# A change to a kernel

A Trainium2 kernel in raw Bass. Each change is traced through the code before it is run; then its result is given, and at the end why.

## The inputs

The reference program's inputs, by name, type and shape:

~~~text
x: float32 [8, 112, 256]
ctx_1024: float32 [8, 375, 256]
mask_Bx1xSxS2_bk1: bool [8, 1, 112, 375]
g_xattn: float32 [1]
g_ffn: float32 [1]
L0_xattn_Wq: float32 [256, 256]
L0_xattn_bq: float32 [256]
L0_xattn_Wk: float32 [256, 256]
L0_xattn_bk: float32 [256]
L0_xattn_Wv: float32 [256, 256]
L0_xattn_bv: float32 [256]
L0_xattn_Wo: float32 [256, 256]
L0_xattn_bo: float32 [256]
L0_ffn_W1: float32 [256, 64]
L0_ffn_b1: float32 [64]
L0_ffn_W2: float32 [64, 8]
L0_ffn_b2: float32 [8]
L0_ffn_Wa: float32 [8, 256, 1024]
L0_ffn_Wb: float32 [8, 1024, 256]
~~~

## The kernel

This version passes the check below. Parts that the changes do not touch are left out, as marked.

~~~python
from contextlib import ExitStack
import concourse.bass as bass
from concourse import mybir
F32 = mybir.dt.float32
F16 = mybir.dt.float16
BF16 = mybir.dt.bfloat16
U8 = mybir.dt.uint8
U32 = mybir.dt.uint32
ALU = mybir.AluOpType
ACT = mybir.ActivationFunctionType
AX = mybir.AxisListType
B, SQ, D, SK = 8, 112, 256, 375
NH, HD = 16, 16
DT = D // 128
KC = 3
CK = SK // KC
PAIRS = NH // 2
COUPLES = PAIRS // 2
HP = PAIRS // 2
# ... lines 20 to 25 left out
WSCALE = 64.0
CHUNK = 1024
PART = 512
PARTS = 8
# ... lines 30 to 36 stand in the diff
MISC_BANKS, TAIL_BANKS = (4, 6, 7), (6, 7)
def parts_at(b, slot):
# ... lines 39 to 46 left out
def there(b):
    return 0 <= b < B
# ... lines 49 to 62 stand in the diff
    "X2T": lambda i: ("pooled_done", i + 1), "BO": lambda i: ("bo_ready", 1), "MX0": lambda i: ("ms_done", 2 * i + 1),
    "MX1": lambda i: ("ms_done", 2 * i + 2), "CX0": lambda i: ("cx0_done", i + 1),
    "CX1": lambda i: ("cx1_done", i + 1), "Q": lambda i: ("qlo_done", i + 1), "OT": lambda i: ("on_done", i + 1),
    "K0": lambda i: ("klo_done", 2 * i + 1), "K1": lambda i: ("klo_done", 2 * i + 2), "ON": lambda i: ("ot_done", i + 1),
    "OP": lambda i: ("yo_done", i + 1), "H": lambda i: ("h_act", i + 1), "L": lambda i: ("lg_done", i + 1),
    "W": lambda i: ("wbc_done", i + 1),
}
class Spare:
# ... lines 71 to 84 left out
    def full(self, name):
        return self.at[name] + 1
# ... lines 87 to 96 left out
class Steps:
    def __init__(self, eng, sem):
        self.eng, self.sem, self.n = eng, sem, 0
    def link(self, ins):
        ins.then_inc(self.sem, 1)
        self.n += 1
        self.eng.wait_ge(self.sem, self.n)
def need(eng, sem, n):
    if n > 0:
        eng.wait_ge(sem, n)
def flamingo_layer(nc, x, ctx, mask, g_xattn, g_ffn, Wq, bq, Wk, bk, Wv, bv, Wo, bo,
                   W1, b1, W2, b2, Wa, Wb, out):
    with ExitStack() as stack:
        def sb(name, shape, dt=F32):
            return stack.enter_context(nc.sbuf_tensor(name, shape, dt))
        def sem(name):
            return stack.enter_context(nc.semaphore(name))
        k_scr = nc.dram_tensor("k_scr", [B, DT, HD, 2, PAIRS, SK], F16).ap()
        q_scr = nc.dram_tensor("q_scr", [B, DT, 2, HD, PAIRS, SQ], F16).ap()
        r_scr = nc.dram_tensor("r_scr", [B, SQ, D], F32).ap()
# ... lines 117 to 124 left out
        bo_r = sb("bo_r", [128, D])
# ... lines 126 to 129 left out
        gates = sb("gates", [128, 2])
        tgate = sb("tgate", [128, 2])
# ... lines 132 to 138 stand in the diff
        ctxT = sb("ctxT", [128, DT, SK])
        k_hl = sb("k_hl", [128, DT, 2, SK], F16)
        q_hl = sb("q_hl", [128, DT, 2, SQ], F16)
        kst = sb("kst", [128, 2, PAIRS * SK], F16)
        qbd = sb("qbd", [128, 2, 2, PAIRS, SQ], F16)
# ... lines 144 to 159 stand in the diff
        mv = sb("mv", [SQ, 2])
        ve = sb("ve", [SQ, 1])
# ... lines 162 to 164 left out
        stat2 = sb("stat2", [SQ, 6])
        mv2 = sb("mv2", [SQ, 2])
        ve2 = sb("ve2", [SQ, 1])
        nm2 = sb("nm2", [SQ, 1])
        rstd2 = sb("rstd2", [SQ, 1])
        nmr2 = sb("nmr2", [SQ, 1])
# ... lines 171 to 188 left out
        kst_flat = kst[:].rearrange("p a f -> p (a f)")
        h_f = kst_flat[0:SQ, 0:2 * FF].bitcast(F32)
        ob = [kst_flat[0:SQ, 2 * FF + 2 * D * i:2 * FF + 2 * D * (i + 1)].bitcast(F32) for i in range(2)]
        rb = [xa[:], kst_flat[0:SQ, 2 * FF + 4 * D:2 * FF + 6 * D].bitcast(F32)]
        hT = stage[:].rearrange("p a f -> p (a f)")[:, 0:FT * SQ].bitcast(F16)
        bank = stack.enter_context(nc.psum_tensor("bank", [128, 8, 512], F32))
        spare = Spare()
        names = ("wk_loaded wq_loaded wv_loaded wo_loaded bk_loaded bq_loaded bv_loaded const_loaded g_loaded "
                 "ident_ready pick_ready zeroed gates_ready wq_scaled wo_scaled bo_ready tfw_done x_loaded ctx_loaded mask_loaded xr_loaded "
                 "k_written0 k_written1 q_written kq_in00 kq_in01 kq_in10 kq_in11 r_written x2_written "
                 "part_loaded0 part_loaded1 part_loaded2 scaled hi_done lo_done "
                 "pe_s1 pe_st pe_pv misc_full dve_max act_exp act_o parts_done ms_done xr_ready "
                 "v_done xt_done pooled_done cx0_done cx1_done qhi_done qlo_done khi_done klo_done on_done ot_done yo_done "
                 "mask_ready ln1_var ln1_rstd xn_done ln2_var ln2_rstd x2_done x2hi_done x2lo_done res_done pool_chain dve_step "
                 "h_act lg_done nmx_done e_done idx_done wdiag_done wbc_done idx_loaded "
                 "g1_done gelu_done ht_full hthi_done htlo_done g2_done y_done r_loaded0 r_loaded1 x2b_loaded0 x2b_loaded1 out_written0 out_written1").split()
        s = {n: sem(n) for n in names}
        k_written = [s["k_written0"], s["k_written1"]]
        kq_in = [[s["kq_in00"], s["kq_in01"]], [s["kq_in10"], s["kq_in11"]]]
        r_loaded = [s["r_loaded0"], s["r_loaded1"]]
        x2b_loaded = [s["x2b_loaded0"], s["x2b_loaded1"]]
        out_written = [s["out_written0"], s["out_written1"]]
        part_loaded = [s["part_loaded%d" % i] for i in range(RING // 2)]
        def tile(b, g, c):
            return (b * COUPLES + g) * KC + c
# ... lines 214 to 217 left out
        def spare_bank(name):
            return bank[:, spare.bank(name), :]
# ... lines 220 to 224 left out
        def full(eng, name):
            eng.wait_ge(s["misc_full"], spare.full(name))
        block = stack.enter_context(nc.Block())
        @block.sync
        def _(sp):
            def load_x(b):
                if there(b):
                    need(sp, s["xt_done"], b)
                    sp.dma_start(xa[:, :], x[b, :, :]).then_inc(s["x_loaded"], 16)
            def load_ctx(b):
# ... lines 235 to 241 stand in the diff
                    sp.dma_start(mask_s[:, :], mask[b, :, :]).then_inc(s["mask_loaded"], 16)
            def write_q(b):
                if there(b):
                    for a in range(2):
                        sp.wait_ge(s["qlo_done" if a else "qhi_done"], b + 1 if a else 2 * b + 2)
                        for t in range(DT):
                            sp.dma_start(q_scr[b, t, a, :, :, :].rearrange("i j f -> j i f"),
                                         q_hl[:, t, a, :]).then_inc(s["q_written"], 16)
            def write_k(b, t):
                if there(b):
                    sp.wait_ge(s["klo_done"], b * 2 + t + 1)
                    sp.dma_start(k_scr[b, t, :, :, :, :].rearrange("i a j f -> j i a f"),
                                 k_hl[:, t, :, :]).then_inc(k_written[t], 16)
            def read_q(b, h):
                if there(b):
                    sp.wait_ge(s["q_written"], b * 64 + 64)
# ... lines 258 to 260 left out
                    for e in range(2):
                        sp.dma_start(qbd[64 * e:64 * e + 64, b % 2, e, HP * h:HP * h + HP, :].rearrange("p j f -> p (j f)"),
                                     bass.AP(q_scr.tensor, (b * DT + e) * (HD * 2 * run) + HP * h * SQ,
                                             [[run, 2 * HD], [0, 2], [1, HP * SQ]])).then_inc(kq_in[b % 2][h], 16)
            def read_k(b, h):
                if there(b):
                    need(sp, s["pe_st"], tile(b - 2, 2 * h + 2, 0))
# ... lines 268 to 284 stand in the diff
                    sp.dma_start(x2_scr[b, :, :], x2T[:].rearrange("p a f -> p (a f)")).then_inc(s["x2_written"], 16)
            def load_r(b):
                sp.wait_ge(s["r_written"], b * 16 + 16)
                sp.dma_start(rb[b % 2], r_scr[b, :, :]).then_inc(r_loaded[b % 2], 16)
            def load_x2(b):
                sp.wait_ge(s["x2_written"], b * 16 + 16)
                sp.dma_start(x2b[:, b % 2, :], x2_scr[b, :, :]).then_inc(x2b_loaded[b % 2], 16)
            def store_index(g):
                sp.wait_ge(s["idx_done"], g + 1)
                b0, n = ROUTES[g]
                sp.dma_start(idx_row[:, b0 * TOPK:(b0 + n) * TOPK], pidx[g][0:n, 0:TOPK]).then_inc(s["idx_loaded"], 16)
            def store_out(b):
                sp.wait_ge(s["y_done"], b + 1)
                sp.dma_start(out[b, :, :], ob[b % 2]).then_inc(out_written[b % 2], 16)
            load_x(0)
            load_ctx(0)
            sp.dma_start(wqkvo[:, 2, :, :], view_w(Wv)).then_inc(s["wv_loaded"], 16)
            for b in range(-2, B):
# ... lines 303 to 318 stand in the diff
                    load_x2(0)
# ... lines 320 to 328 stand in the diff
            store_out(0)
            load_r(2)
            load_x2(2)
            store_r(B - 1)
            store_x2(B - 1)
# ... lines 334 to 340 left out
            for i in range(2):
                sp.wait_ge(out_written[i], 16 * (B // 2))
        @block.gpsimd
        def _(pool):
# ... lines 345 to 358 left out
            def scale_part(k):
                st = stage[:, k % RING, :]
                pool.wait_ge(part_loaded[k % RING // 2], 16 * (k // RING) + 16)
                g.tensor_scalar(st, st, WSCALE, 1.0, ALU.mult, ALU.mult).then_inc(s["scaled"], 1)
            def lo_part(k):
                pool.wait_ge(s["hi_done"], k + 1)
                g.tensor_tensor(part_dst(k, 1), stage[:, k % RING, :], part_dst(k, 0), ALU.subtract).then_inc(s["lo_done"], 1)
            def norm(ve_, nm_, rstd_, nmr_, ready, n, signal):
                pool.wait_ge(ready, n)
                chain.link(g.tensor_tensor(rstd_[:, :], ve_[:, :], half[0:SQ, :], ALU.pow))
                g.tensor_tensor(nmr_[:, :], nm_[:, :], rstd_[:, :], ALU.mult).then_inc(signal, 1)
            def norm1(b):
                if there(b):
                    norm(ve, nm, rstd, nmr, s["ln1_var"], b + 1, s["ln1_rstd"])
            def norm2(b):
                if there(b):
                    norm(ve2, nm2, rstd2, nmr2, s["ln2_var"], b + 1, s["ln2_rstd"])
            def add_bo(b):
# ... lines 377 to 383 stand in the diff
                            base=0, pattern=[[-1, 128]], channel_multiplier=1).then_inc(s["ident_ready"], 1)
            norm1(0)
            for k in range(0, RING, 2):
                load_parts(k)
            pool.wait_ge(s["ident_ready"], 1)
            chain.link(g.tensor_copy(ident_b[:, :], ident[0:SQ, 0:SQ]))
            chain.link(g.memset(one[:, :], 1.0))
            chain.link(g.memset(ms[:].rearrange("p a f -> p (a f)"), 0.0))
# ... lines 392 to 398 stand in the diff
            g.dma_start(bo_r[:, :], bass.AP(bo.tensor, 0, [[0, 128], [1, D]])).then_inc(s["const_loaded"], 16)
            g.dma_start(w1_s[:, :, :], W1.rearrange("(t p) n -> p t n", p=128)).then_inc(s["const_loaded"], 16)
            g.dma_start(w2_s[:, :], W2).then_inc(s["const_loaded"], 16)
            g.dma_start(b1_c[:, :], b1.rearrange("(p o) -> p o", o=1), allow_slow_non_contiguous=True).then_inc(s["const_loaded"], 16)
            g.dma_start(b2_r[:, :], bass.AP(b2.tensor, 0, [[0, B], [1, NZ]])).then_inc(s["const_loaded"], 16)
            for b in range(-2, B):
                for slot in range(4):
# ... lines 406 to 420 stand in the diff
        def _(act):
            a = nc.scalar
# ... lines 423 to 427 left out
            a.dma_start(gates[:, 0:1], bass.AP(g_xattn.tensor, 0, [[0, 128], [1, 1]])).then_inc(s["g_loaded"], 16)
            a.dma_start(gates[:, 1:2], bass.AP(g_ffn.tensor, 0, [[0, 128], [1, 1]])).then_inc(s["g_loaded"], 16)
            a.dma_start(wqkvo[:, 3, :, :], view_w(Wo)).then_inc(s["wo_loaded"], 16)
            def exp_tile(b, g, c):
                if there(b):
# ... lines 433 to 435 left out
                    a.activation(pT[:, t % PRING, :], bank[0:CK, ST_BANKS[t % len(ST_BANKS)], 0:QUAD], ACT.Exp).then_inc(s["act_exp"], 1)
            def o_copy(b):
                if there(b):
                    act.wait_ge(s["pe_pv"], b * COUPLES + COUPLES)
                    if b > 0:
                        full(act, ("OT", b - 1))
                    a.activation(o_sb[:, :], bank[:, O_BANK, 0:QUAD], ACT.Copy).then_inc(s["act_o"], 1)
            def xt_copy(b):
                if there(b):
                    name = ("XT", b)
                    full(act, name)
                    a.activation(tT[:, :], spare_bank(name)[:, 0:DT * SQ], ACT.Copy).then_inc(s["xt_done"], 1)
            def ot_copy(b):
                if there(b):
                    name = ("ON", b)
                    full(act, name)
                    a.activation(tT[:, :], spare_bank(name)[:, 0:DT * SQ], ACT.Copy).then_inc(s["ot_done"], 1)
            def x2_hi(b):
                if there(b):
                    name = ("X2T", b)
                    full(act, name)
                    need(act, s["x2_written"], b * 16)
                    a.activation(x2T[:, 0, :], spare_bank(name)[:, 0:DT * SQ], ACT.Copy).then_inc(s["x2hi_done"], 1)
            def mask_bias(b):
                if there(b):
                    act.wait_ge(s["mask_loaded"], b * 16 + 16)
                    need(act, s["dve_max"], s1_no(b - 1, 0, 0))
                    need(act, s["pe_st"], tile(b - 1, 0, 0))
                    a.activation(maskb[:, b % 2, 0:SK], mask_s[:, :], ACT.Copy, scale=MASKED).then_inc(s["mask_ready"], 1)
            def normed(b):
                if there(b):
                    act.wait_ge(s["ln1_rstd"], b + 1)
                    a.activation(xa[:, :], xa[:, :], ACT.Identity, bias=nmr[:, :], scale=rstd[:, :]).then_inc(s["xn_done"], 1)
# ... lines 469 to 476 stand in the diff
                    full(act, name)
                    c, n = ((0, 2), (2, 1))[half_]
                    at = (b % 2) * (KC * NH * VC) + c * (NH * VC)
                    a.activation(bass.AP(vp, at, [[2 * KC * NH * VC, CK], [VC, n * NH], [1, HD]]),
                                 spare_bank(name)[0:CK, 0:n * D].rearrange("p (h i) -> p h i", i=HD), ACT.Copy).then_inc(s["v_done"], 1)
            def tanh_gates():
                act.wait_ge(s["g_loaded"], 32)
                a.activation(tgate[:, :], gates[:, :], ACT.Tanh).then_inc(s["gates_ready"], 1)
                act.wait_ge(s["gates_ready"], 1)
                act.wait_ge(s["wo_loaded"], 16)
                wo = wqkvo[:, 3, :, :].rearrange("p t n -> p (t n)")
                a.activation(wo, wo, ACT.Copy, scale=tgate[:, 0:1]).then_inc(s["wo_scaled"], 1)
            def max_copy(b, h):
                if there(b):
# ... lines 491 to 497 stand in the diff
                    full(act, name)
                    a.activation(ctxT[:, 0, :], spare_bank(name)[:, 0:SK], ACT.Copy).then_inc(s["cx0_done"], 1)
            def q_hi(b):
                if there(b):
                    name = ("Q", b)
                    full(act, name)
                    need(act, s["q_written"], b * 64)
                    for t in range(DT):
                        a.activation(q_hl[:, t, 0, :], spare_bank(name)[:, t * SQ:(t + 1) * SQ], ACT.Identity,
                                     bias=bq_c[:, t:t + 1]).then_inc(s["qhi_done"], 1)
            def k_hi(b, t):
                if there(b):
# ... lines 510 to 512 left out
                    a.activation(k_hl[:, t, 0, :], spare_bank(name)[:, 0:SK], ACT.Identity, bias=bk_c[:, t:t + 1]).then_inc(s["khi_done"], 1)
            def w_hi(k):
                if 0 <= k < NPART:
                    act.wait_ge(s["scaled"], k + 1)
                    a.activation(part_dst(k, 0), stage[:, k % RING, :], ACT.Copy).then_inc(s["hi_done"], 1)
            def route_hidden(g):
                n = ROUTES[g][1]
                act.wait_ge(s["const_loaded"], 80)
                full(act, ("H", g))
                a.activation(h_s[:, 0:n], spare_bank(("H", g))[0:RH, 0:n], ACT.Tanh, bias=b1_c[:, :], scale=1.0 / SQ).then_inc(s["h_act"], 1)
            def route_exp(g):
                n = ROUTES[g][1]
                act.wait_ge(s["nmx_done"], g + 1)
                a.activation(ez[0:n, :], lg[0:n, :], ACT.Exp, bias=nmx[0:n, :], accum_out=zs[0:n, :]).then_inc(s["e_done"], 1)
# ... lines 527 to 529 left out
            a.activation(wq, wq, ACT.Copy, scale=HD ** -0.5).then_inc(s["wq_scaled"], 1)
            for b in range(-2, B):
# ... lines 532 to 535 left out
                exp_tile(b, 0, 2)
                mask_bias(n)
# ... lines 538 to 548 stand in the diff
                if b == -2:
                    act.wait_ge(s["bq_loaded"], 16)
                    a.activation(bq_c[:, :], bq_c[:, :], ACT.Copy, scale=HD ** -0.5).then_inc(s["wq_scaled"], 1)
                    act.wait_ge(s["wq_scaled"], 2)
                    act.wait_ge(s["bk_loaded"], 16)
                q_hi(m)
                k_hi(m, 0)
                k_hi(m, 1)
# ... lines 557 to 581 stand in the diff
                a.activation(h_f[:, hf * 512:(hf + 1) * 512], bank[0:SQ, hf, :], ACT.Gelu_apprx_tanh,
                             scale=1.0 / WSCALE).then_inc(s["gelu_done"], 1)
            def ht_hi(u, hf):
                if hf == 0:
                    act.wait_ge(s["wbc_done"], 1 if u // TOPK < ROUTES[1][0] else 2)
                act.wait_ge(s["ht_full"], u * 2 + hf + 1)
                need(act, s["g2_done"], u)
# ... lines 589 to 594 stand in the diff
            for u in range(B * TOPK):
                for hf in range(2):
# ... lines 597 to 612 left out
        def _(dve):
            v = nc.vector
            st = Steps(dve, s["dve_step"])
            def row_max(b, p):
                if there(b):
                    if p == 0:
                        dve.wait_ge(s["mask_ready"], b + 1)
                    for e in range(2):
                        dve.wait_ge(s["pe_s1"], s1_no(b, p, e) + 1)
                        v.tensor_tensor_reduce(out=bank[0:SQ, e, 0:SK], in0=bank[0:SQ, e, 0:SK], in1=maskb[:, b % 2, 0:SK],
                                               scale=-1.0, scalar=3.0e38, op0=ALU.add, op1=ALU.min,
# ... lines 624 to 635 stand in the diff
                st.link(v.tensor_scalar(nm_[:, :], mv_[:, 0:1], -1.0, None, ALU.mult))
                v.tensor_scalar(ve_[:, :], mv_[:, 1:2], EPS, None, ALU.add).then_inc(ready, 1)
            def ln1_stats(b):
                if there(b):
                    dve.wait_ge(s["x_loaded"], b * 16 + 16)
                    layernorm_stats(xa[:, :], stat, mv, ve, nm, s["ln1_var"])
            def cx_copy(b):
                if there(b):
                    name = ("CX1", b)
                    full(dve, name)
                    v.tensor_copy(ctxT[:, 1, :], spare_bank(name)[:, 0:SK]).then_inc(s["cx1_done"], 1)
            def k_lo(b, t):
                if there(b):
                    dve.wait_ge(s["khi_done"], b * 2 + t + 1)
                    v.scalar_tensor_tensor(out=k_hl[:, t, 1, :], in0=spare_bank(("K%d" % t, b))[:, 0:SK], scalar=bk_c[:, t:t + 1],
                                           in1=k_hl[:, t, 0, :], op0=ALU.add, op1=ALU.subtract).then_inc(s["klo_done"], 1)
            def q_lo(b):
                if there(b):
                    name = ("Q", b)
                    dve.wait_ge(s["qhi_done"], 2 * b + 2)
                    for t in range(DT):
                        ins = v.scalar_tensor_tensor(out=q_hl[:, t, 1, :], in0=spare_bank(name)[:, t * SQ:(t + 1) * SQ], scalar=bq_c[:, t:t + 1],
                                                     in1=q_hl[:, t, 0, :], op0=ALU.add, op1=ALU.subtract)
                    ins.then_inc(s["qlo_done"], 1)
            def o_rows(b):
                if there(b):
                    name = ("OT", b)
                    full(dve, name)
                    src = spare_bank(name)[0:SQ, :].rearrange("q (p e i) -> q p e i", e=2, i=32)
                    st.link(v.reciprocal(rinv[:, :].rearrange("q (p e o) -> q p e o", e=2, o=1), src[:, :, :, HD:HD + 1]))
                    v.tensor_tensor(bass.AP(rows, 0, [[D, SQ], [HD, PAIRS], [D // 2, 2], [1, HD]]), src[:, :, :, 0:HD],
                                    bass.AP(rinv, 0, [[NH, SQ], [2, PAIRS], [1, 2], [0, HD]]), ALU.mult).then_inc(s["on_done"], 1)
            def residual(b):
                if there(b):
# ... lines 670 to 682 stand in the diff
                    dve.wait_ge(s["x2hi_done"], b + 1)
                    src = spare_bank(("X2T", b))[:, 0:DT * SQ]
                    v.tensor_tensor(x2T[:, 1, :], src, x2T[:, 0, :], ALU.subtract).then_inc(s["x2lo_done"], 1)
                    v.tensor_reduce(pooled[:, :, b:b + 1], src.rearrange("p (t f) -> p t f", t=DT), AX.X,
                                    ALU.add).then_inc(s["pooled_done"], 1)
            def route_logits(g):
                n = ROUTES[g][1]
                full(dve, ("L", g))
                v.tensor_tensor(lg[0:n, :], spare_bank(("L", g))[0:n, 0:NZ], b2_r[0:n, :], ALU.add).then_inc(s["lg_done"], 1)
                dve.wait_ge(s["lg_done"], g + 1)
                st.link(v.max(top[0:n, :], lg[0:n, :]))
                v.tensor_scalar(nmx[0:n, :], top[0:n, 0:1], -1.0, None, ALU.mult).then_inc(s["nmx_done"], 1)
            def route_top(g):
                n = ROUTES[g][1]
                dve.wait_ge(s["e_done"], g + 1)
                st.link(v.reciprocal(zr[0:n, :], zs[0:n, :]))
                st.link(v.tensor_scalar(pz[0:n, :], ez[0:n, :], zr[0:n, :], None, ALU.mult))
                st.link(v.max(ptop[0:n, :], pz[0:n, :]))
                v.max_index(pidx[g][0:n, :], ptop[0:n, :], pz[0:n, :]).then_inc(s["idx_done"], 1)
                st.link(v.tensor_reduce(ts[0:n, :], ptop[0:n, 0:TOPK], AX.X, ALU.add))
                st.link(v.reciprocal(tr[0:n, :], ts[0:n, :]))
                st.link(v.tensor_scalar(wz[0:n, :], ptop[0:n, 0:TOPK], tr[0:n, :], None, ALU.mult))
                v.tensor_tensor(wdiag[0:n, 0:n, :], bass.AP(wz, 0, [[TOPK, n], [0, n], [1, TOPK]]),
                                bass.AP(ident, 0, [[128, n], [1, n], [0, TOPK]]), ALU.mult).then_inc(s["wdiag_done"], 1)
            def route_shares(g):
                b0, n = ROUTES[g]
                full(dve, ("W", g))
                v.tensor_copy(wbc[:, b0 * TOPK:(b0 + n) * TOPK], spare_bank(("W", g))[:, 0:n * TOPK]).then_inc(s["wbc_done"], 1)
# ... lines 711 to 727 stand in the diff
                    dve.wait_ge(s["wq_scaled"], 2)
                q_lo(m)
                o_rows(o)
# ... lines 731 to 743 stand in the diff
                if b == -1:
                    dve.wait_ge(s["const_loaded"], 80)
                    dve.wait_ge(s["gates_ready"], 1)
                    full(dve, ("BO", 0))
                    v.scalar_tensor_tensor(out=bo_r[0:SQ, :], in0=bo_r[0:SQ, :], scalar=tgate[0:SQ, 0:1], in1=spare_bank(("BO", 0))[0:SQ, 0:D],
# ... lines 749 to 756 stand in the diff
                b, k = u // TOPK, u % TOPK
                if k == 0:
                    dve.wait_ge(s["wbc_done"], 1 if b < ROUTES[1][0] else 2)
                for hf in range(2):
                    dve.wait_ge(s["hthi_done"], u * 2 + hf + 1)
                    v.scalar_tensor_tensor(out=hT[:, FT * SQ + hf * 448:FT * SQ + hf * 448 + 448], in0=bank[:, 2 + hf, 0:448],
# ... lines 763 to 768 stand in the diff
                if u == 3:
                    residual(B - 1)
                if u == 4:
                    result(B - 1)
# ... lines 773 to 779 left out
                if k == TOPK - 1:
# ... lines 781 to 783 left out
                    v.scalar_tensor_tensor(out=ob[b % 2], in0=bank[0:SQ, 4 + b % 2, 0:D], scalar=tf_w[0:SQ, :], in1=rb[b % 2],
                                           op0=ALU.mult, op1=ALU.add).then_inc(s["y_done"], 1)
        @block.tensor
        def _(pe):
            T = nc.tensor
            wq_s, wk_s, wv_s, wo_s = (wqkvo[:, n, :, :] for n in range(4))
            def use(name):
# ... lines 791 to 793 left out
                return spare_bank(name)
            def use_full(ins):
                ins.then_inc(s["misc_full"], 1)
# ... lines 797 to 803 stand in the diff
                                 start=True, stop=True).then_inc(s["pe_s1"], 1)
            def st_tile(b, g, c):
                if there(b):
                    t = tile(b, g, c)
                    need(pe, s["act_exp"], t - len(ST_BANKS) + 1)
                    o = bank[:, ST_BANKS[t % len(ST_BANKS)], 0:QUAD]
                    w = 128 if c < KC - 1 else CK
                    T.matmul(o[0:w, :].rearrange("k (j q) -> k j q", j=4), maskb[:, b % 2, c * CK:c * CK + w],
                             bass.AP(ident_b, 0, [[SQ, SQ], [0, 4], [1, SQ]]), start=True, stop=False)
                    for i in range(2):
                        p = 2 * g + i
                        T.matmul(o[0:w, i * 2 * SQ:(i + 1) * 2 * SQ].rearrange("k (e q) -> k e q", e=2),
                                 kst[:, b % 2, p * SK + c * CK:p * SK + c * CK + w], qbd[:, b % 2, :, p, :],
                                 start=False, stop=False)
# ... lines 818 to 824 stand in the diff
                if there(b):
                    pe.wait_ge(s["act_exp"], tile(b, g, 2) + 1)
# ... lines 827 to 829 left out
                    for c in range(KC):
                        for j in range(4):
                            h = (j % 2) * PAIRS + 2 * g + j // 2
                            ins = T.matmul(bank[32 * j:32 * j + VC, O_BANK, g * SQ:(g + 1) * SQ], vp[:, b % 2, c, h, :],
                                           pT[:, tile(b, g, c) % PRING, j * SQ:(j + 1) * SQ], start=(c == 0), stop=(c == KC - 1))
                    ins.then_inc(s["pe_pv"], 1)
# ... lines 836 to 842 stand in the diff
            def k_proj(name, b, t):
                pe.wait_ge(s["wk_loaded"], 16)
# ... lines 845 to 864 left out
            def q_proj(name, b):
                pe.wait_ge(s["wq_scaled"], 1)
# ... lines 867 to 873 left out
            def bv_out(name, b):
                pe.wait_ge(s["bv_loaded"], 16)
                pe.wait_ge(s["wo_scaled"], 1)
                m = use(name)
                for t in range(DT):
                    ins = T.matmul(m[0:SQ, 0:D], bass.AP(bv_c, t, [[DT, 128], [0, SQ]]), wo_s[:, t, :], start=(t == 0), stop=(t == DT - 1))
                use_full(ins)
            def max_t(name, b, h):
# ... lines 882 to 888 stand in the diff
                for g in range(COUPLES):
                    ins = T.transpose(m[0:SQ, g * 128:(g + 1) * 128], o_sb[:, g * SQ:(g + 1) * SQ], ident[:, :])
                use_full(ins)
# ... lines 892 to 897 left out
            def o_proj(name, b):
                pe.wait_ge(s["wo_scaled"], 1)
                pe.wait_ge(s["ot_done"], b + 1)
                m = use(name)
                for t in range(DT):
                    ins = T.matmul(m[0:SQ, 0:D], tT[:, t * SQ:(t + 1) * SQ], wo_s[:, t, :], start=(t == 0), stop=(t == DT - 1))
                use_full(ins)
            def x2_t(name, b):
# ... lines 906 to 912 stand in the diff
                pe.wait_ge(s["const_loaded"], 80)
                pe.wait_ge(s["pooled_done"], b0 + n)
# ... lines 915 to 929 left out
            def put(name):
# ... lines 931 to 937 left out
                elif kind in ("MX0", "MX1"):
                    max_t(name, i, int(kind[2]))
                else:
# ... lines 941 to 947 stand in the diff
                    st_tile(b, slot, 0)
# ... lines 949 to 956 stand in the diff
            pe.wait_ge(s["idx_loaded"], 16)
# ... lines 958 to 1039 left out
~~~

## The check

Each version is built for the chip and then run in the instruction-level simulator with its race detector on. The run must end, and the outputs must be finite and agree with the reference within bounds. A version can fail by a data race, a semaphore race, a deadlock, NaN or inf, wrong values, a read of memory that it has not written, or a refusal by the build. The simulator fills memory that was never written with NaN and refuses most reads of bytes that still belong to an earlier tile. The race detector takes semaphore waits and drains, with what follows from them, as order. Queue order serves between TensorE's matmuls and transposes, except in the row-tile case below; on another engine it does not order a compute instruction's write after an earlier compute instruction's read, whatever the distance. It also counts as data races, when nothing orders them, two engines on one PSUM bank and 32-partition quadrant, reads included; two matmuls from different row tiles of one tiling mode into one bank and quadrant; and two Pool instructions in which different Q7 cores both read or both write the same 16 partitions, the cores being counted from each operand's start partition. A wait on an engine's compute instruction covers its earlier compute instructions. Most reads of SBUF or PSUM bytes last written under another tensor's name are refused, padding included.

## Change 1, to the kernel above

~~~diff
--- before.py
+++ after.py
@@ -30,7 +30,7 @@
 NPART = NZ * PARTS
 RING = 6
 PRING = 5
-ROUTES = ((0, B - 2), (B - 2, 2))
+ROUTES = ((0, B - 3), (B - 3, 3))
 VC = HD + 1
 ST_BANKS = (2, 3)
 O_BANK = 5
@@ -49,14 +49,13 @@
 def slot_uses(b, slot):
     n, m, o = b + 1, b + 2, b - 1
     every = (
-        (("V0", n), ("XT", m), ("V1", n), ("X2T", b - 2), ("MX1", b), ("CX0", m), ("CX1", m)),
-        (("Q", m), ("OT", o), ("K0", m), ("K1", m)),
+        (("V0", n), ("XT", m), ("V1", n), ("MX1", b), ("CX0", m), ("CX1", m)),
+        (("Q", m), ("OT", o), ("K0", m), ("K1", m), ("X2T", b - 2)),
         (("ON", o),),
         (("MX0", n), ("OP", o)),
     )
-    route = (None, ("H", 0), ("L", 0), ("W", 0))[slot]
-    more = [route] if b == B - 1 and route else [("BO", 0)] if (b, slot) == (-1, 3) else []
-    return [u for u in every[slot] if there(u[1])] + more
+    more = {(B - 2, 3): ("H", 0), (B - 1, 0): ("L", 0), (B - 1, 2): ("W", 0), (-1, 3): ("BO", 0)}.get((b, slot))
+    return [u for u in every[slot] if there(u[1])] + ([more] if more else [])
 TAIL = (("X2T", B - 2), ("OT", B - 1), ("ON", B - 1), ("OP", B - 1), ("X2T", B - 1), ("H", 1), ("L", 1), ("W", 1))
 FREED = {
     "V0": lambda i: ("v_done", 2 * i + 1), "V1": lambda i: ("v_done", 2 * i + 2), "XT": lambda i: ("xt_done", i + 1),
@@ -132,7 +131,7 @@
         tf_w = sb("tf_w", [128, 1])
         ident = sb("ident", [128, 128])
         ident_b = sb("ident_b", [SQ, SQ], BF16)
-        pick = sb("pick", [128, 8, 128], BF16)
+        pick = sb("pick", [128, 4, 128], BF16)
         half = sb("half", [128, 1])
         one = sb("one", [B, 1])
         ctx_s = sb("ctx_s", [CK, KC, D])
@@ -144,16 +143,17 @@
         vp = sb("vp", [CK, 2, KC, NH, VC])
         pT = sb("pT", [CK, PRING, QUAD])
         mask_s = sb("mask_s", [SQ, SK], U8)
-        maskb = sb("maskb", [SQ, 2, KC * 128], BF16)
-        ms = sb("ms", [128, 2, SQ], BF16)
+        maskb = sb("maskb", [SQ, 2, SK], BF16)
+        ms = sb("ms", [128, COUPLES, SQ], BF16)
         negmax = sb("negmax", [SQ, 2, NH])
         rest = sb("rest", [SQ, 8])
-        parts = sb("parts", [SQ, 2, 3, 8], BF16)
+        parts = sb("parts", [SQ, COUPLES, 3, 4], BF16)
         o_sb = sb("o_sb", [128, QUAD])
         rinv = sb("rinv", [SQ, NH])
         xa = sb("xa", [SQ, D])
         tT = sb("tT", [128, DT * SQ])
-        xr = sb("xr", [SQ, D])
+        xr = sb("xr", [SQ, 2, D])
+        x2 = sb("x2", [SQ, D])
         rows = sb("rows", [SQ, D])
         x2T = sb("x2T", [128, 2, DT * SQ], F16)
         stat = sb("stat", [SQ, 6])
@@ -235,7 +235,8 @@
                 if there(b):
                     need(sp, s["cx1_done"], b)
                     need(sp, s["cx0_done"], b)
-                    sp.dma_start(ctx_s[:, :, :], ctx[b, :, :].rearrange("(c r) d -> r c d", r=CK)).then_inc(s["ctx_loaded"], 16)
+                    for lo, hi in ((0, SQ), (SQ, CK)):
+                        sp.dma_start(ctx_s[lo:hi, :, :], ctx[b, :, :].rearrange("(c r) d -> r c d", r=CK)[lo:hi, :, :]).then_inc(s["ctx_loaded"], 16)
             def load_mask(b):
                 if there(b):
                     need(sp, s["mask_ready"], b)
@@ -268,17 +269,18 @@
                     need(sp, s["dve_max"], s1_no(b - 2, 4 * h + 4, 0))
                     for e in range(2):
                         sp.wait_ge(k_written[e], b * 16 + 16)
-                        sp.dma_start(kst[64 * e:64 * e + 64, b % 2, HP * h * SK:HP * (h + 1) * SK],
-                                     bass.AP(k_scr.tensor, (b * DT + e) * (HD * 2 * PAIRS * SK) + HP * h * SK,
-                                             [[0, 2], [PAIRS * SK, HD * 2], [1, HP * SK]])).then_inc(kq_in[b % 2][h], 16)
+                        for i in range(2):
+                            sp.dma_start(kst[64 * e + 32 * i:64 * e + 32 * i + 32, b % 2, HP * h * SK:HP * (h + 1) * SK],
+                                         bass.AP(k_scr.tensor, (b * DT + e) * (HD * 2 * PAIRS * SK) + HP * h * SK,
+                                                 [[PAIRS * SK, HD * 2], [1, HP * SK]])).then_inc(kq_in[b % 2][h], 16)
             def load_xr(b):
                 if there(b):
-                    need(sp, s["r_written"], b * 16)
-                    sp.dma_start(xr[:, :], x[b, :, :]).then_inc(s["xr_loaded"], 16)
+                    need(sp, s["r_written"], b * 16 - 16)
+                    sp.dma_start(xr[:, b % 2, :], x[b, :, :]).then_inc(s["xr_loaded"], 16)
             def store_r(b):
                 if there(b):
                     sp.wait_ge(s["res_done"], b + 1)
-                    sp.dma_start(r_scr[b, :, :], xr[:, :]).then_inc(s["r_written"], 16)
+                    sp.dma_start(r_scr[b, :, :], xr[:, b % 2, :]).then_inc(s["r_written"], 16)
             def store_x2(b):
                 if there(b):
                     sp.wait_ge(s["x2lo_done"], b + 1)
@@ -303,16 +305,17 @@
                 n, m, o = b + 1, b + 2, b - 1
                 read_q(n, 1)
                 read_k(n, 1)
+                load_xr(o)
+                load_mask(m)
                 load_x(m + 1)
-                load_mask(m)
+                load_ctx(m + 1)
+                write_q(m)
                 store_r(b - 2)
-                load_ctx(m + 1)
-                store_x2(b - 2)
-                write_q(m)
                 write_k(m, 0)
                 write_k(m, 1)
-                load_xr(o)
+                store_x2(b - 2)
                 if b == B - 1:
+                    store_index(0)
                     sp.wait_ge(s["xt_done"], B)
                     load_r(0)
                     sp.wait_ge(s["misc_full"], spare.full(("V1", B - 1)))
@@ -320,9 +323,8 @@
                     load_x2(1)
                 read_q(m, 0)
                 read_k(m, 0)
-            store_index(0)
+            load_xr(B - 1)
             store_r(B - 2)
-            load_xr(B - 1)
             sp.wait_ge(s["pe_st"], tile(B, 0, 0))
             load_r(1)
             store_x2(B - 2)
@@ -377,7 +379,7 @@
                 if there(b):
                     pool.wait_ge(s["bo_ready"], 1)
                     pool.wait_ge(s["xr_loaded"], b * 16 + 16)
-                    g.tensor_tensor(xr[:, :], xr[:, :], bo_r[0:SQ, :], ALU.add).then_inc(s["xr_ready"], 1)
+                    g.tensor_tensor(xr[:, b % 2, :], xr[:, b % 2, :], bo_r[0:SQ, :], ALU.add).then_inc(s["xr_ready"], 1)
             chain.link(g.memset(half[:, :], -0.5))
             chain.link(g.memset(ident[:, :], 0.0))
             g.affine_select(out=ident[:, :], in_=ident[:, :], compare_op=ALU.not_equal, fill=1.0,
@@ -392,7 +394,7 @@
             chain.link(g.memset(pick[:].rearrange("p a f -> p (a f)"), 0.0))
             for c in range(3):
                 ins = g.affine_select(out=pick[:, :, :], in_=pick[:, :, :], compare_op=ALU.not_equal, fill=1.0,
-                                      base=-8 * c, pattern=[[-1, 8], [0, 128]], channel_multiplier=1)
+                                      base=-4 * c, pattern=[[-1, 4], [0, 128]], channel_multiplier=1)
                 if c < 2:
                     chain.link(ins)
             ins.then_inc(s["pick_ready"], 1)
@@ -406,15 +408,17 @@
                     ks = parts_at(b, slot)
                     for k in parts_at(b + (slot + 1) // 4, (slot + 1) % 4):
                         scale_part(k)
+                    if slot == 0:
+                        norm2(b - 2)
                     if slot == 2:
-                        norm1(b + 3)
                         add_bo(b - 1)
                     if slot == 3:
-                        norm2(b - 1)
+                        norm1(b + 3)
                     for k in ks:
                         lo_part(k)
                         if k % 2:
                             load_parts(k + RING - 1)
+            norm2(B - 2)
             add_bo(B - 1)
             norm2(B - 1)
         @block.scalar
@@ -469,8 +473,10 @@
             def normed2(b):
                 if there(b):
                     act.wait_ge(s["ln2_rstd"], b + 1)
-                    full(act, ("ON", b))
-                    a.activation(rows[:, :], xr[:, :], ACT.Identity, bias=nmr2[:, :], scale=rstd2[:, :]).then_inc(s["x2_done"], 1)
+                    need(act, s["res_done"], b)
+                    if b > 0:
+                        full(act, ("X2T", b - 1))
+                    a.activation(x2[:, :], xr[:, b % 2, :], ACT.Identity, bias=nmr2[:, :], scale=rstd2[:, :]).then_inc(s["x2_done"], 1)
             def v_copy(b, half_):
                 if there(b):
                     name = ("V%d" % half_, b)
@@ -491,7 +497,8 @@
                     name = ("MX%d" % h, b)
                     full(act, name)
                     need(act, s["pe_st"], tile(b - 1, 2 * h + 2, 0))
-                    a.activation(ms[0:24, h, :], spare_bank(name).bitcast(BF16)[0:24, 0:SQ], ACT.Copy).then_inc(s["ms_done"], 1)
+                    a.activation(ms[0:12, 2 * h:2 * h + 2, :].rearrange("r c q -> r (c q)"),
+                                 spare_bank(name).bitcast(BF16)[0:12, 0:2 * SQ], ACT.Copy).then_inc(s["ms_done"], 1)
             def cx_copy(b):
                 if there(b):
                     name = ("CX0", b)
@@ -538,11 +545,11 @@
                 v_copy(n, 0)
                 xt_copy(m)
                 v_copy(n, 1)
-                x2_hi(b - 2)
                 max_copy(b, 1)
                 cx_copy(m)
                 for k in parts_at(b, 0):
                     w_hi(k)
+                normed2(b - 2)
                 exp_tile(b, 1, 0)
                 exp_tile(b, 1, 1)
                 exp_tile(b, 1, 2)
@@ -557,25 +564,25 @@
                 for k in parts_at(b, 1):
                     w_hi(k)
                 if b == B - 1:
-                    route_hidden(0)
+                    route_exp(0)
                 exp_tile(b, 2, 0)
                 exp_tile(b, 2, 1)
                 exp_tile(b, 2, 2)
+                x2_hi(b - 2)
                 ot_copy(o)
                 for k in parts_at(b, 2):
                     w_hi(k)
-                if b == B - 1:
-                    route_exp(0)
                 exp_tile(b, 3, 0)
                 exp_tile(b, 3, 1)
                 exp_tile(b, 3, 2)
                 max_copy(n, 0)
-                normed(m + 1)
                 for k in parts_at(b, 3):
                     w_hi(k)
+                normed(m + 1)
                 if b == -2:
                     tanh_gates()
-                normed2(o)
+                if b == B - 2:
+                    route_hidden(0)
             def gelu(u, hf):
                 act.wait_ge(s["g1_done"], u * 2 + hf + 1)
                 need(act, s["ht_full"], u * 2 - 1 + hf)
@@ -589,6 +596,7 @@
                 a.activation(hT[:, hf * 448:hf * 448 + 448], bank[:, 2 + hf, 0:448], ACT.Copy,
                              scale=wbc[:, u:u + 1]).then_inc(s["hthi_done"], 1)
             o_copy(B - 1)
+            normed2(B - 2)
             act.wait_ge(s["lo_done"], NPART)
             gelu(0, 0)
             gelu(0, 1)
@@ -624,12 +632,14 @@
                                                accum_out=negmax[:, b % 2, 2 * p + e:2 * p + e + 1]).then_inc(s["dve_max"], 1)
             def split_max(b, h):
                 if there(b):
-                    src = negmax[:, b % 2, 8 * h:8 * h + 8]
+                    src = negmax[:, b % 2, 8 * h:8 * h + 8].rearrange("q (c j) -> q c j", j=4)
+                    left = rest[:, :].rearrange("q (c j) -> q c j", j=4)
+                    one_, two, three = (parts[:, 2 * h:2 * h + 2, i, :] for i in range(3))
                     dve.wait_ge(s["dve_max"], s1_no(b, 4 * h + 4, 0))
-                    st.link(v.tensor_copy(parts[:, h, 0, :], src))
-                    st.link(v.tensor_tensor(rest[:, :], src, parts[:, h, 0, :], ALU.subtract))
-                    st.link(v.tensor_copy(parts[:, h, 1, :], rest[:, :]))
-                    v.tensor_tensor(parts[:, h, 2, :], rest[:, :], parts[:, h, 1, :], ALU.subtract).then_inc(s["parts_done"], 1)
+                    st.link(v.tensor_copy(one_, src))
+                    st.link(v.tensor_tensor(left, src, one_, ALU.subtract))
+                    st.link(v.tensor_copy(two, left))
+                    v.tensor_tensor(three, left, two, ALU.subtract).then_inc(s["parts_done"], 1)
             def layernorm_stats(src, stat_, mv_, ve_, nm_, ready):
                 st.link(v.bn_stats(stat_[:, :], src))
                 st.link(v.bn_aggr(mv_[:, :], stat_[:, :]))
@@ -670,13 +680,13 @@
                     name = ("OP", b)
                     full(dve, name)
                     dve.wait_ge(s["xr_ready"], b + 1)
-                    v.tensor_tensor(xr[:, :], spare_bank(name)[0:SQ, 0:D], xr[:, :], ALU.add).then_inc(s["yo_done"], 1)
+                    v.tensor_tensor(xr[:, b % 2, :], spare_bank(name)[0:SQ, 0:D], xr[:, b % 2, :], ALU.add).then_inc(s["yo_done"], 1)
                     dve.wait_ge(s["yo_done"], b + 1)
-                    layernorm_stats(xr[:, :], stat2, mv2, ve2, nm2, s["ln2_var"])
+                    layernorm_stats(xr[:, b % 2, :], stat2, mv2, ve2, nm2, s["ln2_var"])
             def result(b):
                 if there(b):
                     dve.wait_ge(s["x2_done"], b + 1)
-                    v.scalar_tensor_tensor(out=xr[:, :], in0=rows[:, :], scalar=tgate[0:SQ, 1:2], in1=xr[:, :], op0=ALU.mult,
+                    v.scalar_tensor_tensor(out=xr[:, b % 2, :], in0=x2[:, :], scalar=tgate[0:SQ, 1:2], in1=xr[:, b % 2, :], op0=ALU.mult,
                                            op1=ALU.add).then_inc(s["res_done"], 1)
             def x2_lo(b):
                 if there(b):
@@ -711,17 +721,16 @@
             v.memset(qbd[:].rearrange("p a e j f -> p (a e j f)"), 0.0).then_inc(s["zeroed"], 1)
             v.memset(vp[:].rearrange("p a c h i -> p (a c h i)"), 1.0).then_inc(s["zeroed"], 1)
             v.memset(bank[:, O_BANK, :], 0.0).then_inc(s["zeroed"], 1)
-            v.memset(maskb[:].rearrange("p a f -> p (a f)"), 0.0).then_inc(s["zeroed"], 1)
             ln1_stats(0)
-            dve.wait_ge(s["zeroed"], 4)
+            dve.wait_ge(s["zeroed"], 3)
             for b in range(-2, B):
                 n, m, o = b + 1, b + 2, b - 1
                 row_max(b, 6)
                 row_max(b, 7)
                 split_max(b, 1)
-                result(b - 2)
-                x2_lo(b - 2)
                 cx_copy(m)
+                if b == B - 1:
+                    route_logits(0)
                 row_max(n, 0)
                 row_max(n, 1)
                 if b == -2:
@@ -731,13 +740,15 @@
                 if b == -2:
                     dve.wait_ge(s["bk_loaded"], 16)
                 k_lo(m, 0)
+                result(b - 2)
                 k_lo(m, 1)
+                if b == B - 1:
+                    route_top(0)
                 row_max(n, 2)
                 row_max(n, 3)
                 split_max(n, 0)
+                x2_lo(b - 2)
                 ln1_stats(m + 1)
-                if b == B - 1:
-                    route_logits(0)
                 row_max(n, 4)
                 row_max(n, 5)
                 residual(o)
@@ -749,8 +760,6 @@
                                            op0=ALU.mult, op1=ALU.add).then_inc(s["bo_ready"], 1)
                     v.tensor_scalar(tf_w[:, :], tgate[:, 1:2], 1.0 / WSCALE, None, ALU.mult).then_inc(s["tfw_done"], 1)
                 if b == B - 1:
-                    route_top(0)
-                    result(o)
                     dve.wait_ge(s["tfw_done"], 1)
                     route_shares(0)
             for u in range(B * TOPK):
@@ -763,6 +772,7 @@
                                            scalar=wbc[:, u:u + 1], in1=hT[:, hf * 448:hf * 448 + 448],
                                            op0=ALU.mult, op1=ALU.subtract).then_inc(s["htlo_done"], 1)
                 if u == 0:
+                    result(B - 2)
                     x2_lo(B - 2)
                 if u == 1:
                     o_rows(B - 1)
@@ -797,7 +807,7 @@
             def s1(b, p):
                 if there(b):
                     if p % HP == 0:
-                        pe.wait_ge(kq_in[b % 2][p // HP], 64 * (b // 2 + 1))
+                        pe.wait_ge(kq_in[b % 2][p // HP], 96 * (b // 2 + 1))
                     for e in range(2):
                         need(pe, s["dve_max"], s1_no(b, p, e) - 1)
                         T.matmul(bank[0:SQ, e, 0:SK], qbd[:, b % 2, e, p, :], kst[:, b % 2, p * SK:(p + 1) * SK],
@@ -818,7 +828,7 @@
                     if c == 0:
                         pe.wait_ge(s["ms_done"], 2 * b + g // 2 + 1)
                     for j in range(4):
-                        ins = T.matmul(o[0:w, j * SQ:(j + 1) * SQ], pick[:, 4 * (g % 2) + j, 0:w], ms[:, g // 2, :],
+                        ins = T.matmul(o[0:w, j * SQ:(j + 1) * SQ], pick[:, j, 0:w], ms[:, g, :],
                                        start=False, stop=(j == 3))
                     ins.then_inc(s["pe_st"], 1)
             def pv(b, g):
@@ -836,7 +846,7 @@
             def ctx_t(name, b, t):
                 m = use(name)
                 if t == 0:
-                    pe.wait_ge(s["ctx_loaded"], b * 16 + 16)
+                    pe.wait_ge(s["ctx_loaded"], b * 32 + 32)
                 for c in range(KC):
                     ins = T.transpose(m[:, c * CK:(c + 1) * CK], ctx_s[:, c, t * 128:(t + 1) * 128], ident[0:CK, 0:CK])
                 use_full(ins)
@@ -882,7 +892,9 @@
                 pe.wait_ge(s["pick_ready"], 1)
                 pe.wait_ge(s["parts_done"], 2 * b + h + 1)
                 m = use(name).bitcast(BF16)
-                use_full(T.transpose(m[0:24, 0:SQ], parts[:, h, :, :].rearrange("q c h -> q (c h)"), ident_b[:, :]))
+                for i in range(2):
+                    ins = T.transpose(m[0:12, i * SQ:(i + 1) * SQ], parts[:, 2 * h + i, :, :].rearrange("q c j -> q (c j)"), ident_b[:, :])
+                use_full(ins)
             def o_t(name, b):
                 pe.wait_ge(s["act_o"], b + 1)
                 m = use(name)
@@ -906,7 +918,7 @@
                 pe.wait_ge(s["x2_done"], b + 1)
                 m = use(name)
                 for t in range(DT):
-                    ins = T.transpose(m[:, t * SQ:(t + 1) * SQ], rows[:, t * 128:(t + 1) * 128], ident[0:SQ, 0:SQ])
+                    ins = T.transpose(m[:, t * SQ:(t + 1) * SQ], x2[:, t * 128:(t + 1) * 128], ident[0:SQ, 0:SQ])
                 use_full(ins)
             def route_h(name, g):
                 b0, n = ROUTES[g]
@@ -941,7 +953,7 @@
                     {"XT": x_t, "X2T": x2_t, "BO": bv_out, "Q": q_proj, "OT": o_t, "ON": o_back,
                      "OP": o_proj, "H": route_h, "L": route_l, "W": route_w}[kind](name, i)
             pe.wait_ge(s["ident_ready"], 1)
-            pe.wait_ge(s["zeroed"], 4)
+            pe.wait_ge(s["zeroed"], 3)
             for b in range(-2, B):
                 for slot in range(4):
                     n, p = (b, 6) if slot == 0 else (b + 1, 2 * slot - 2)
@@ -949,8 +961,8 @@
                     s1(n, p)
                     st_tile(b, slot, 1)
                     pv(b if slot else b - 1, (slot - 1) % COUPLES)
+                    st_tile(b, slot, 2)
                     s1(n, p + 1)
-                    st_tile(b, slot, 2)
                     for name in slot_uses(b, slot):
                         put(name)
             pv(B - 1, COUPLES - 1)
~~~

### Trace

1. Hunks in order.
- `ROUTES` becomes (0,5),(5,3).
- `slot_uses`: X2T moves to slot 1; H0 to (6,3), L0 to (7,0), W0 to (7,2).
- `pick` has 4 planes; `maskb` loses its padding; `ms` and `parts` are per couple; `xr` is doubled; `x2` is new.
- `load_ctx` uses two DMAs (`ctx_loaded`); `read_k` uses four (`kq_in`).
- `load_xr`/`store_r` use `b % 2` and a weaker `r_written` wait. SP order changes, with `store_index(0)` earlier.
- Pool: `add_bo` halves, `pick` constants, `norm1`/`norm2` moved.
- ACT: `normed2` writes `x2`; `max_copy` copies 12 rows; calls are reordered.
- DVE: `split_max`, residual/result halves; the `maskb` memset is removed and `zeroed` drops from 4 to 3; calls are reordered.
- PE: 96 for `kq_in`, 32 for `ctx_loaded`, two transposes in `max_t`, `x2_t` from `x2`, s1/st order.

2. Routing. H0 at (6,3) needs `pooled_done` 5, from `x2_lo(4)`. DVE calls it in iteration 6 after `row_max(7,3)`, and it needs ACT `x2_hi(4)` after `exp_tile(6,2,2)`. PE has already issued X2T(4) in slot 1 and the tiles in slot 2, so H0 is reached. L0 at (7,0) follows `route_hidden(0)` at the end of ACT's iteration 6. `route_logits(0)`, `route_exp(0)`, `route_top(0)`, then W0 run forward. The tail calls for group 1 and the `pidx` shapes are left out.

3. `maskb` padding. Do 128-wide reads overrun 375? c=0 reads 0:128, c=1 reads 125:253, c=2 reads `CK` columns, 250:375. `maskb[:, b % 2, 0:SK]` is written whole by `mask_bias`, so the memset is not needed. `zeroed` then receives three increments, and the printed waits ask for 3. Any other wait on it is in lines left out.

4. Maxima. `parts[q, couple, i, j]` flattens to row 4i+j; `pick` is one where the partition equals 4c+j. `negmax` column 8h+4c+j is couple 2h+c, head j, matching `ms[:, g, :]`. Rows 12 to 127 of `ms` are zeroed by Pool's memset. The bf16 transposes write 112 columns each, an even count from columns 0 and 112, so each pair fills an aligned word. `max_copy` reads 0:224 of 12 rows, exactly what was written.

5. Counts. `kq_in` takes 2 q DMAs and 4 k DMAs per half, 6·16=96, as the wait says. Each k DMA covers 32 partitions with 32 rows of source. `ctx_loaded` takes 32 per batch; both DMAs follow `need(sp, s["cx1_done"], b)`, so the previous batch was consumed.

6. `x2`. `normed2(b)` overwrites it after `need(act, s["res_done"], b)` (DVE's read of b-1) and `full(act, ("X2T", b - 1))` (PE's read of b-1). `nm2` and `ve2` are rewritten by `residual(b)`, after `result(b-1)` waited for `x2_done`, which follows Pool's use. `rows` is rewritten by `o_rows(b)` after full OT(b), which PE issues after ON(b-1). These accesses are ordered.

7. Deadlock in the new order? ACT `normed2(b-2)` needs `norm2(b-2)` in Pool's slot 0, fed by `residual(b-2)` in DVE's iteration b-1. X2T(b-2) in slot 1 follows. DVE `result(b-2)` and `x2_lo(b-2)` come behind calls that do not need them. For the last trip, ACT has `normed2(B-2)` before `lo_done`, and Pool's `norm2(B-2)` comes after its parts. No cycle is visible.

8. `xr` bytes. `load_xr(b)` waits `r_written` for b-1 stores, batches 0 to b-2; b-2 is the half's previous owner. When load 5 is issued at SP iteration 6, stores 0 to 3 have been issued and 64 is asked, so the half is free. The bytes are not raced there.

9. `xr_loaded` as a count. Before, `need(sp, s["r_written"], b * 16)` put load b after the whole use of b-1, hence after `pool.wait_ge(s["xr_loaded"], ...)`. Does anything replace that? Take loads 0 and 1. Load 0 goes out in SP iteration 1, load 1 in iteration 2 with `need(..., 0)`, no wait. Before load 1, SP printed waits include `k_written` for batch 3, `pe_st` for all batch 1, and `dve_max` for batch 1. PE's `st_tile(1,3,2)` comes before OP(0), so it does not need `residual(0)`. ACT's `exp_tile(1,3,1)` needs scaling of slot 2's parts, which Pool does in slot 1, while `add_bo(0)` is in Pool's slot 2. Slot 3's parts are scaled before `add_bo(0)` too. None of these implies `xr_loaded` reached 16. Thus both loads may be in flight, and the Pool wait for 16 can be met by a mixture of their increments. The Trainium skill's DMA page says up to 16 engines finish independently, and two DMAs in flight on one semaphore let the wait pass early. `read_q` has waits left out, so this place rests on them to a degree.

10. `r_written` in the tail. SP now runs `load_xr(B - 1)` first, whose wait is 7·16-16=96, stores 0 to 5. Then `store_r(6)` is issued, then `load_r(1)` (32), `store_x2(6)`, `store_out(0)`, `load_r(2)` (48), `load_x2(2)`, `store_r(7)`. Nothing asks for 112 in between. Does `res_done` 8 imply store 6 landed? `result(7)` writes half 1 and waits on `x2_done`; store 6 reads half 0. `load_xr(7)` was issued before store 6, so its chain does not carry it. `store_out(0)`'s `y_done` follows `load_r(0)`, which asks only 16. The removed order had `load_xr(B-1)` waiting 112 after `store_r(B-2)`. Hence stores 6 and 7 can both be in flight on `r_written`, and a wait for 112, as `load_r(6)` would make, comes after both are issued. Same-queue DMA completion is not FIFO on the DMA page.

11. `x2_written` in contrast: `x2_hi(7)` waits for 7·16 before store 7 can start, which keeps one store at a time.

12. Weighing. The arithmetic, shapes and printed chains hold. The weaker wait in `load_xr` protects the halves but no longer separates successive DMAs on `xr_loaded`, nor stores 6 and 7 on `r_written`. In time the earlier DMA would usually be long done, so values would come out right; a detector going by order should still report it, first at `xr_loaded`. The forecast is a semaphore race, with a pass if left-out waits close it.

Verdict before the run: it fails with a semaphore race (chance of passing: 35 in 100).

### Result

The version failed with a semaphore race.

~~~text
SemaphoreRace: SP (I-216) increments semaphore 120:xr_loaded from 16 to 32 and is not ordered after Pool (I-643)'s wait for it >= 16, which can be met by SP (I-171) (incremented it to 16) and also by this update: on hardware the wait may pass after either.
~~~

## Trying a fix

Step 9 found it: SP's load 1 (I-216) raises `xr_loaded` from 16 to 32, unordered after Pool's `add_bo(0)` wait (I-643), which load 0 (I-171) should meet. `load_xr` must follow the previous `xr_ready`. Stores 6 and 7 of step 10 are kept apart in `store_r`.

~~~diff
--- before.py
+++ after.py
@@ -277,8 +277,10 @@
                 if there(b):
                     need(sp, s["r_written"], b * 16 - 16)
+                    need(sp, s["xr_ready"], b)
                     sp.dma_start(xr[:, b % 2, :], x[b, :, :]).then_inc(s["xr_loaded"], 16)
             def store_r(b):
                 if there(b):
                     sp.wait_ge(s["res_done"], b + 1)
+                    need(sp, s["r_written"], b * 16)
                     sp.dma_start(r_scr[b, :, :], xr[:, b % 2, :]).then_inc(s["r_written"], 16)
             def store_x2(b):
~~~

Load b now follows `add_bo(b - 1)` and its wait; store 7 follows a wait for 112, so `load_r(6)` counts stores 0 to 6 only. No count changes and both halves stay. SP in iteration b waits for Pool's slot 2 of iteration b-1, whose inputs were issued earlier, so no cycle appears. The remaining risk is a second fault in the reordered calls or left-out waits. Chance of passing: 77 in 100.

The patched version passed the check.

The pass confirms that load b ordered after `xr_ready` b closes the race; this was not run on a chip. It cures the fault and gives up the overlap of load b with load b-1 and `add_bo(b - 1)`; what SP issues after load b stands behind the added wait too. "`load_xr` must follow" is too strong: a semaphore per half would also do. The `store_r` wait, not tested alone, guards `load_r(6)`, a guess at left-out lines.

## Why change 1 failed

The rule: an increment that a `>=` wait did not count is safe when it is ordered after that wait or after the increments which the wait counted; ordered after neither, it races when the wait can be met by it in place of a counted one. The message states the first half, and the Trainium skill's DMA page gives the ground: up to 16 engines finish independently, so two DMAs in flight can fill one count early. A chip could thus add `bo_r` to rows of `xr` not yet landed (not run).

Before the change, `need(sp, s["r_written"], b * 16)` protected the pair: store b-1 had landed, and it follows `res_done`, `xr_ready` and so Pool's wait.

The trace in hindsight. The forecast before the run was right. Step 9 decided it, and its reservation about the left-out lines of `read_q` is settled, since they do not order the pair.

Step 10 is left open. `load_xr(B - 1)` asks 96, and in the failing version no printed wait for 112 stands between `store_r(B - 2)` and `store_r(B - 1)`. The wait "as `load_r(6)` would make" lies in left-out lines. The patched version adds a wait for 112 before the last store, so its pass does not show whether that place was a fault.

To carry over. When a buffer is doubled and the wait before its refill is loosened by one trip, check whether that wait also kept successive DMAs on one completion semaphore apart. If so, give each half its own semaphore, or order the next DMA after the wait that counts the previous one or after the increments which that wait counts.
